# A change to a kernel

A Trainium2 kernel in raw Bass. Each change is traced through the code before it is run; then its result is given, and at the end why.

## The inputs

The reference program's inputs, by name, type and shape:

~~~text
x: float32 [32, 64, 1024]
itok_B_0_15: int32 [32]
itok_B_3_7: int32 [32]
L0_cond_weights: float32 [16, 64, 64]
L0_ffn_weight: float32 [1024, 1024]
L0_ffn_lora_A: float32 [8, 1024, 16]
L0_ffn_lora_B: float32 [8, 16, 1024]
L0_ffn_gw1: float32 [32, 1024]
L0_ffn_gb1: float32 [32]
L0_ffn_ln_gamma: float32 [32]
L0_ffn_ln_beta: float32 [32]
L0_ffn_gw2: float32 [8, 32]
L0_ffn_gb2: float32 [8]
L1_cond_weight: float32 [8, 1024, 1024]
L1_ffn_w_gate: float32 [2752, 1024]
L1_ffn_w_up: float32 [2752, 1024]
L1_ffn_w_down: float32 [1024, 2752]
~~~

## The kernel

This version passes the check below. Parts that the changes do not touch are left out, as marked.

~~~python
from contextlib import ExitStack
import concourse.bass as bass
from concourse import mybir
F32 = mybir.dt.float32
F16 = mybir.dt.float16
I8 = mybir.dt.int8
I32 = mybir.dt.int32
U8 = mybir.dt.uint8
I16 = mybir.dt.int16
ALU = mybir.AluOpType
ACT = mybir.ActivationFunctionType
X = mybir.AxisListType.X
ds = bass.ds
P = 128
NB, SEQ, D = 32, 64, 1024
NTOK = NB * SEQ
NT = NTOK // P
KC = D // P
H = D // 2
E, R, GH = 8, 16, 32
ER = E * R
CAPACITY = 3 * NTOK // E
NADP = 8
NSLOT = (NB + NADP) // 2
INNER = 2752
IC = (INNER + P - 1) // P
LAST = INNER - (IC - 1) * P
GRP = 512
HALF = GRP // 2
NP = IC // 2
NG = NTOK // GRP
TPG = GRP // P
READ_DUMMY, WRITE_DUMMY, SECOND_DUMMY = NB, NB + 2, NB + 3
ACT_COLS = (NB + 4) * SEQ
# ... lines 35 to 39 left out
BITS = 15360.0
LN_EPS = 1e-5
# ... lines 42 to 49 stand in the diff
NX1 = 3
NSG = 3
NSD = 6
QT = NT // 4
MIXES = {0: (0, 1), 1: (2,), 2: (3,), 3: (4,), 4: (5,), 5: (6, 7), 6: (8,), 7: (9,), 8: (10,), 9: (11, 12), 10: (13,),
         11: (14,), 12: (15,)}
# ... lines 56 to 65 stand in the diff
         10: (14,), 11: (15,), 12: ()}
GATE_STEPS = ((1, 0, 0, True), (3, 3, 2, True), (4, 4, 1, True), (5, 5, 3, True),
# ... lines 68 to 70 left out
def build_program(nc, x, adapter_id, cond_id, cond_w, w0, lora_a, lora_b, gw1, gb1, ln_g, ln_b, gw2, gb2,
                  w1, w_gate, w_up, w_down, out):
    ctx = ExitStack()
    with ctx:
        def sb(name, shape, dt):
            return ctx.enter_context(nc.sbuf_tensor(name, shape, dt))
        def sem(name):
            return ctx.enter_context(nc.semaphore(name))
        w1s_dram = nc.dram_tensor("w1s_scratch", [NADP, KC, P, 2 * D], F16, kind="Internal").ap()
        x1_dram = nc.dram_tensor("x1_scratch", [NTOK, D], F32, kind="Internal").ap()
        wa_dram = nc.dram_tensor("wa_scratch", [NP, P, 2, 7 * H], F16, kind="Internal").ap()
        wb_dram = nc.dram_tensor("wb_scratch", [7, P, NP, H], F16, kind="Internal").ap()
        act_t = sb("act_t", [P, 2, KC, ACT_COLS], F16)
        region_q = sb("region_q", [P, 66 * 1024], U8)
        region_w = sb("region_w", [P, 80 * 1024], U8)
# ... lines 86 to 108 left out
        lora_a_nat = view(region_w, 44, [KC, E, R], F32)
        lora_b_nat = view(region_w, 48, [D], F32)
        stat_gate = [view(region_w, 40 + 5.5 * i, [PIECE_G], F32) for i in range(NSG)]
# ... lines 112 to 120 left out
        stat_in = [view(region_q, 7.25 * i, [PIECE], F32) for i in range(4)] + \
# ... lines 122 to 126 left out
        wa = [view(region_q, 28 + 8 * i, [8, H], F16) for i in range(2)]
        gate_s = [view(region_q, 48, [GRP], F32), view(region_w, 77, [GRP], F32)]
# ... lines 129 to 131 left out
        ring_b = [r[:, 0:NP * H].rearrange("p (t d) -> p t d", t=NP) for r in ring]
        p1_s, u2_s, c22_s, c12_s, c21_s = [view(region_q, 28 + 2 * i, [GRP], F32) for i in range(5)]
        dp1, du2, du5 = [[view(region_q, 28 + 2 * (3 * i + j), [H], F32) for i in range(2)] for j in range(3)]
        t32 = view(region_q, 40, [4, HALF], F32)
        z32 = view(region_q, 44, [2, GRP], F32)
        res = [view(region_q, 50 + 4 * i, [D], F32) for i in range(TPG)]
        iop = view(region_w, 0, [2, NP, 7, HALF], F16)
        ident = sb("ident", [P, P], F32)
        ident16 = sb("ident16", [P, P], F16)
        ones = sb("ones", [P, P], F32)
        g1b = sb("g1b", [P, GH], F32)
        lng = sb("lng", [P, GH], F32)
        lnb = sb("lnb", [P, GH], F32)
        g2b = sb("g2b", [P, E], F32)
# ... lines 146 to 153 stand in the diff
        nclip = sb("nclip", [P, 3], F32)
        inv = sb("inv", [P, 3], F32)
        inter_c = sb("inter_c", [P, 1], F32)
        out_c = sb("out_c", [P, 1], F32)
        ixi = sb("ixi", [1, NFIELD], I32)
# ... lines 159 to 169 left out
        hid = view(region_w, 74.0, [QT, GH], F32)
        hid2 = view(region_w, 74.5, [QT, GH], F32)
        row = view(region_w, 75.0, [8, NT], F32)
        gts = view(region_w, 76.0, [6, NT, E], F32)
        cnt = sb("cnt", [P, 2, E], F32)
        okay = sb("okay", [P, 2, E], F32)
# ... lines 176 to 181 stand in the diff
        ids_loaded = sem("ids_loaded")
        small_loaded = sem("small_loaded")
        gw1_loaded = sem("gw1_loaded")
        lora_loaded = sem("lora_loaded")
# ... lines 186 to 207 left out
        tmp_copied = sem("tmp_copied")
        gate_step = sem("gate_step")
        quarter_step = sem("quarter_step")
# ... lines 211 to 225 left out
        x1_high = sem("x1_high")
        x1_low = sem("x1_low")
# ... lines 228 to 234 stand in the diff
        mean_done = sem("mean_done")
        scales_ready = sem("scales_ready")
        z_done = sem("z_done")
        z_copied_a = sem("z_copied_a")
        z_copied_v = sem("z_copied_v")
        z_transposed = sem("z_transposed")
        z_high = sem("z_high")
        z_low = sem("z_low")
# ... lines 243 to 249 left out
        q_out = [sem(f"q_out{i}") for i in range(3)]
# ... lines 251 to 256 left out
        gu_done = sem("gu_done")
        gate_scaled = sem("gate_scaled")
        prod_done = sem("prod_done")
# ... lines 260 to 293 left out
        def wait_if(eng, sem, n):
            if not isinstance(n, int) or n > 0:
                eng.wait_ge(sem, n)
# ... lines 297 to 303 left out
        def field(eng, at, i, hi, least=0):
            return eng.value_load(ixi[0:1, ds(at + i, 1)], min_val=least, max_val=hi)
        wd_view = w_down.rearrange("(t p) i -> p t i", p=P)
        def load_q(eng, p, h, n, last=False, kinds=range(3)):
            rows, cols = ((IC - 1) * P, LAST) if last else ((p + h * NP) * P, P)
            for kind in kinds:
                if not isinstance(p, int) or n >= 2:
                    eng.wait_ge(q_turned[kind], n - 1)
                if kind < 2:
                    eng.dma_start((wq_gate, wq_up)[kind][h][0:cols, :], (w_gate, w_up)[kind][ds(rows, cols), :])\
                       .then_inc(wq_loaded[2 * kind + h], 16)
# ... lines 315 to 320 stand in the diff
                          wa[h][:, 1:8, :].rearrange("p a b -> p (a b)")).then_inc(wa_stored[h], 16)
        def store_wb(eng, p):
            eng.wait_ge(wb_ready, p + 1)
            eng.dma_start(wb_dram[:, :, ds(p, 1), :].rearrange("o p a d -> p o (a d)"), wd[:, 0:7, :])\
               .then_inc(wb_stored, 16)
        def bank(s, i):
            return pair[2 * s + i // 2][:, (i % 2) * H:(i % 2 + 1) * H]
        W0_PAIR = (3, 1, 0, 2)
        INDEX_ALL = 7
        FIRST_OPTIONAL = NSLOT - 3
# ... lines 331 to 337 stand in the diff
        @block.sync
        def _(sp):
            def load_x(t):
# ... lines 341 to 344 left out
                sp.dma_start(x_nat[slot][0:SEQ, :], x_rows[ds(b0 * SEQ, SEQ), :]).then_inc(x_loaded[slot], 16)
                sp.dma_start(x_nat[slot][SEQ:P, :], x_rows[ds(b1 * SEQ, SEQ), :]).then_inc(x_loaded[slot], 16)
            def load_w(row_i, j):
                for q in range(4):
                    if j == 0:
                        sp.wait_ge(w0_transposed, q + 1)
# ... lines 351 to 370 stand in the diff
            for r in range(0, KC, 2):
                sp.dma_start(w0_nat[r], w0[r * P:(r + 1) * P, :]).then_inc(w0_loaded[r], 16)
# ... lines 373 to 375 left out
            for dst, src in ((g1b[:, :], gb1), (lng[:, :], ln_g), (lnb[:, :], ln_b),
                             (g2w, gw2.rearrange("e h -> (e h)")), (g2b[:, :], gb2)):
                sp.dma_start(dst, src.partition_broadcast(P)).then_inc(small_loaded, 16)
            sp.wait_ge(index_ready, INDEX_ALL)
            used = field(sp, F_USED, 0, NADP)
            for m in range(NT):
# ... lines 382 to 387 stand in the diff
                if m < 2:
                    load_w(row_i, m)
# ... lines 390 to 392 left out
                for p in SUMS_AT.get(m + 1, ()):
                    load_sum(p)
            def load_rank(r):
                for s in range(2):
                    sp.dma_start_transpose(w1_t[:, (r + 1) % 2, s],
                                           w1s_dram[r].rearrange("o p n -> (o p) n")[:, s * D:(s + 1) * D])\
# ... lines 399 to 405 stand in the diff
            for r in range(1, NADP):
# ... lines 407 to 412 stand in the diff
                with sp.If(used > r):
                    sp.wait_ge(w1_loaded, 32 * r)
                    if r >= 2:
                        sp.wait_ge(z_done, before)
# ... lines 417 to 425 stand in the diff
                load_q(sp, p, 1, 2 * p + 1)
# ... lines 427 to 448 left out
            def store_out(g, tt, done, n):
# ... lines 450 to 453 left out
                sp.dma_start(out_rows[ds(b0 * SEQ, SEQ), :], res[tt][0:SEQ, :]).then_inc(out_stored[tt], 16)
                sp.dma_start(out_rows[ds(b1 * SEQ, SEQ), :], res[tt][SEQ:P, :]).then_inc(out_stored[tt], 16)
# ... lines 456 to 491 left out
        def _(pool):
# ... lines 493 to 517 left out
            pool.memset(act_t[:, :, :, NTOK:ACT_COLS], 0.0).then_inc(consts_ready, 1)
# ... lines 519 to 528 left out
        def _(pe):
            def transpose8(dst, src, idn):
                for k in range(KC):
                    mm = pe.transpose(dst[:, k * P:(k + 1) * P], src[:, k * P:(k + 1) * P], idn[:, :])
# ... lines 533 to 535 left out
            def prep_w0(r):
# ... lines 537 to 542 left out
                transpose8(pair[W0_PAIR[r % 4]], w0_nat[r], ident).then_inc(w0_transposed, 1)
# ... lines 544 to 563 left out
            for k in range(KC):
                mm = pe.transpose(pair[2][:, k * GH:(k + 1) * GH], gw1_nat[0:GH, k * P:(k + 1) * P],
                                  ident[0:GH, 0:GH])
            mm.then_inc(gw1_transposed, 1)
            for r in range(2, KC):
                prep_w0(r)
            def mix(t):
# ... lines 571 to 576 left out
                for k in range(KC):
                    mm = pe.matmul(pair[0][:, k * P:(k + 1) * P], x_nat[slot][:, k * P:(k + 1) * P],
                                   at(cond_bd, t), start=True, stop=True)
                mm.then_inc(y_done, 1)
            def gate(t):
# ... lines 582 to 586 left out
                dst = pair[1][:, s * H:s * H + ER + GH]
                n = 0
                for k in range(KC):
                    for a, b in ((0, 0), (0, 1), (1, 0)):
                        mm = pe.matmul(dst, act_t[:, a, k, t * P:(t + 1) * P], ag[:, b, k, :],
                                       start=(n == 0), stop=(n == 3 * KC - 1))
                        n += 1
                mm.then_inc(tmp_done, 1)
            def main(t, quarters=range(4)):
                acc = pair[2 + t % 2]
                for q in quarters:
# ... lines 598 to 602 left out
                    for k in (2 * q, 2 * q + 1):
                        for a, b in ((0, 0), (0, 1), (1, 0)):
                            for h in range(2):
                                mm = pe.matmul(acc[:, h * H:(h + 1) * H], act_t[:, a, k, t * P:(t + 1) * P],
                                               w0_t[:, 4 * h:4 * h + 4, b, k, :],
                                               start=(k == 0 and a + b == 0), stop=(k == KC - 1 and a == 1))
                    if q == 3:
                        mm.then_inc(main_done, 1)
            def lora_pair(t):
                return pair[t if t < 2 else 3]
            def lora(t):
                if t == 0:
                    pe.wait_ge(tmpw_low, 2)
                elif t == 2:
                    pe.wait_ge(acc_released, NT)
                elif t > 2:
                    pe.wait_ge(x1_ready, t)
                for a, b in ((0, 0), (0, 1), (1, 0)):
                    for h in range(2):
                        mm = pe.matmul(lora_pair(t)[:, h * H:(h + 1) * H], tmpw_t[:, a, t * P:(t + 1) * P],
                                       lb[:, b, h * H:(h + 1) * H], start=(a + b == 0), stop=(a == 1))
                mm.then_inc(lora_done, 1)
            def turn_x1(t):
                pe.wait_ge(x1_ready, t + 1)
                if t == 0:
                    pe.wait_ge(acc_released, NT - 1)
                else:
                    pe.wait_ge(x1_low, t)
                transpose8(pair[2], x1_nat[t % NX1], ident).then_inc(x1_transposed, 1)
            for m in range(NT - 1):
# ... lines 633 to 642 left out
                if m == NT - 3:
                    pe.wait_ge(count_ready, 1)
                    pe.wait_ge(tmp_copied, NT)
# ... lines 646 to 648 left out
            pe.wait_ge(y_low, NT)
            for t in range(NT):
                mm = pe.transpose(pair[t // 8][:, (t % 8) * P:(t % 8 + 1) * P], tmp[:, t, 0:ER], ident[:, :])
                if t % 8 == 7:
                    mm.then_inc(tmpw_transposed, 1)
# ... lines 654 to 658 left out
            def linear(k, s, turn_at={}, lora_at={}):
                rank = field(pe, F_RANK, k, NADP - 1)
                at = field(pe, F_READ, k, NB * SEQ)
                if k == 0:
                    pe.wait_ge(acc_released, NT)
                if k < 2:
                    pe.wait_ge(x1_ready, k + 1)
                pe.wait_ge(x1_low, min(k + 1, NT))
                pe.wait_ge(w1_loaded, rank * 32 + 32)
                wait_if(pe, z_copied_a, k - 1)
                wait_if(pe, z_copied_v, k - 1)
                buf = (rank + 1) % 2
                n = 0
                for c in range(KC):
                    if c in turn_at:
                        wait_if(pe, z_low, k - 1)
# ... lines 675 to 677 left out
                    for a, b in ((0, 0), (0, 1), (1, 0)):
                        for h in range(2):
                            mm = pe.matmul(pair[s][:, h * H:(h + 1) * H], act_t[:, a, c, ds(at, P)],
# ... lines 681 to 683 left out
                mm.then_inc(z_done, 1)
            def linear_t(k, s):
                pe.wait_ge(z_copied_a, k + 1)
                pe.wait_ge(z_copied_v, k + 1)
                pe.wait_ge(x1_low, max(TURNS[min(k + 1, LAST_TURN)]) + 1)
                wait_if(pe, z_low, k)
                transpose8(pair[2], z_nat[s], ident).then_inc(z_transposed, 1)
# ... lines 691 to 701 left out
            def turn_q(n, h, p, kinds=(2, 0, 1)):
                for kind in kinds:
                    pe.wait_ge(*((rounded[kind], n + 1) if kind else ((rounded[0], rounded_odd)[h], p + 1)))
                    if isinstance(n, int) and n < 2 and kind == 2:
                        pe.wait_ge(q_out[0], n + 1)
                    elif isinstance(n, int) and 0 < n <= 2 and kind == 0:
                        pe.wait_ge(q_out[2], n)
                    elif not isinstance(n, int) or n > 0:
                        pe.wait_ge(q_out[kind], n)
                    src = halves((wq_gate[h], wq_up[h], wq_down[h])[kind])
                    dst = q_bank(n, kind)
# ... lines 713 to 720 stand in the diff
            linear_t(k - 5, 0)
# ... lines 722 to 727 left out
            linear_t(k - 3, 0)
# ... lines 729 to 752 stand in the diff
                else:
                    at_g, quarter = g - 1, o - 3
                c = at_g * GRP + quarter % 2 * HALF
                return [act_t[:, a, quarter // 2 * 4 + k, c:c + HALF] for a in range(2)]
            def unit(g, i, s):
# ... lines 758 to 760 left out
                if isinstance(i, int) and i == 0:
# ... lines 762 to 765 left out
                for j in range(7):
# ... lines 767 to 773 left out
                    for h in (1, 0):
                        for k in range(KC // 2):
                            moving = token_op(g, o_b, k)
                            for a in range(2):
                                mm = pe.matmul(bank(s_bank, b)[:, (1 - h) * HALF:(2 - h) * HALF],
# ... lines 779 to 783 left out
                    mm.then_inc(gs_done if j < 6 else step_done, 1)
            def down(g):
                for j in range(7):
# ... lines 787 to 790 left out
                    for part in ((range(0, NP - 1), range(NP - 1, NP)) if j == 0 else (range(NP),)):
                        for tp in range(2):
                            s_bank = (NP + g + tp) % 2
                            if j == 0 and part[0] == 0 and tp == 0:
                                pe.wait_ge(inter_low, NP * g + NP - 1)
                                if g == 0:
                                    for kind in range(3):
                                        pe.wait_ge(q_out[kind], IC)
                            if j == 0 and part[0] == 0 and tp == 1:
                                if g == 0:
                                    pe.wait_ge(prod_done, IC)
                                else:
                                    pe.wait_ge(inter1_done, NP * g)
                            if j == 0 and part[0] > 0 and tp == 0:
# ... lines 805 to 811 left out
                            for p in part:
                                for a in range(2):
                                    mm = pe.matmul(bank(s_bank, b), iop[:, a, p, o_a, tp * P:(tp + 1) * P],
                                                   ring_b[r][:, p], start=(opens and p == 0 and a == 0),
                                                   stop=(not opens or b == 1) and p == NP - 1 and a == 1,
# ... lines 817 to 824 stand in the diff
            with loop(pe, 1, NP - 1) as i:
                turn_q(2 * i + 1, 1, i)
                gate_up(2 * i, 0)
                turn_q(2 * i + 2, 0, i + 1)
                gate_up(2 * i + 1, 1)
            turn_q(IC - 1, 1, NP - 1)
            gate_up(IC - 2, 0)
            gate_up(IC - 1, 1)
# ... lines 833 to 842 left out
        def _(act):
# ... lines 844 to 849 left out
            def y_part(t):
                act.wait_ge(y_done, t + 1)
                high(act_t[:, 0, :, t * P:(t + 1) * P], ps8[0], ACT_SCALE).then_inc(y_high, 1)
            def tmp_part(t):
                s = t % 2
                act.wait_ge(tmp_done, t + 1)
                high(tmp[:, t, :], pair[1][:, s * H:s * H + ER + GH], 1.0 / PROD).then_inc(tmp_copied, 1)
# ... lines 857 to 868 left out
                store_w(j, 3)
# ... lines 870 to 877 stand in the diff
                act.activation(row[:, 2, own], row[:, 1, own], ACT.Sqrt).then_inc(gate_std, 1)
            act.wait_ge(ids_loaded, 48)
            for r in range(1, KC, 2):
# ... lines 881 to 889 stand in the diff
            act.wait_ge(gw1_transposed, 1)
            high(ag[:, 0, :, ER:ER + GH], pair[2][:, 0:KC * GH].rearrange("p (k c) -> p k c", k=KC),
# ... lines 892 to 896 left out
            act.wait_ge(lora_loaded, 16 * (KC + 1))
            high(ag[:, 0, :, 0:ER], lora_a_nat.rearrange("p k e r -> p k (e r)"), WGT_SCALE).then_inc(ag_high, 1)
            high(lb[:, 0, :], lora_b_nat, WGT_SCALE).then_inc(ag_high, 1)
            used = field(act, F_USED, 0, NADP)
            for m in range(1, NT + 1):
                mixes, gates = MIXES.get(m, ()), GATES.get(m, ())
# ... lines 903 to 906 left out
                for t in mixes[1:]:
# ... lines 908 to 916 stand in the diff
                if j < 2:
                    w_step(j)
# ... lines 919 to 924 stand in the diff
                act.wait_ge(tmpw_transposed, i + 1)
                high(tmpw_t[:, 0, i * D:(i + 1) * D], pair[i][:, :], 1.0).then_inc(tmpw_high, 1)
# ... lines 927 to 929 left out
            def x1_part(t):
                act.wait_ge(x1_transposed, t + 1)
                high(act_t[:, 0, :, t * P:(t + 1) * P], ps8[2], ACT_SCALE).then_inc(x1_high, 1)
# ... lines 933 to 935 left out
            def copy_z(k, s):
                act.wait_ge(z_done, k + 1)
                high(z_nat[s][:, 0:H], pair[s][:, 0:H], 1.0 / PROD).then_inc(z_copied_a, 1)
            def high_z(k):
                d0 = field(act, F_WRITE, k, WRITE_DUMMY * SEQ)
                d1 = field(act, F_SECOND, k, SECOND_DUMMY * SEQ)
# ... lines 942 to 948 stand in the diff
                    store_x1(t)
                copy_z(k, k % 2)
                for t in LORAS[k][-1:]:
# ... lines 952 to 959 stand in the diff
            load_q(act, 0, 1, 1, kinds=(2,))
            def round_q(n, h, p):
                for kind in ((1, 2), (1, 2, 0))[h]:
                    act.wait_ge(clipped[kind], n + 1)
                    tile = (wq_gate[h], wq_up[h], wq_down[h])[kind]
                    act.activation(tile, tile, ACT.Copy, bias=ROUND, scale=inv[:, kind:kind + 1])\
                       .then_inc(rounded[kind] if kind else rounded_odd, 1)
            def store_q(n, h, p, kinds=(2, 0, 1)):
                for kind in kinds:
                    act.wait_ge(q_turned[kind], n + 1)
                    src = q_bank(n, kind).bitcast(I16).rearrange("p (a b) -> p a b", a=2)
                    if kind == 0 and (not isinstance(n, int) or n >= 2):
                        act.wait_ge(gu_done, n - 1)
# ... lines 973 to 975 left out
                    if kind < 2:
                        dst = wa[h][:, 2 - 2 * kind:4 - 2 * kind]
                    else:
                        dst = wd[:, 0:8:7] if h == 0 else wd[:, 1:3]
                    act.activation(dst, src, ACT.Copy, bias=-BITS).then_inc(q_out[kind], 1)
# ... lines 981 to 987 stand in the diff
            def copy_p1(g, u, s):
# ... lines 989 to 991 left out
                act.activation(p1_s, bank((s + g) % 2, 0), ACT.Copy).then_inc(p1_copied, 1)
            def down(g):
                for tp in range(2):
# ... lines 995 to 1003 left out
                    act.activation(dp1[tp], bank((NP + g + tp) % 2, 0), ACT.Copy).then_inc(dp1_copied, 1)
            def high_t(g, k):
                act.wait_ge(t_ready, 4 * g + k + 1)
                act.activation(act_t[:, 0, k::4, g * GRP:(g + 1) * GRP],
                               t32[:, :, :].rearrange("p (q a) c -> p q (a c)", q=2), ACT.Copy).then_inc(t_high, 1)
# ... lines 1009 to 1022 left out
            high_z(k - 3)
# ... lines 1024 to 1029 stand in the diff
                with act.If(pairs > n):
                    copy_z(n, n % 2)
# ... lines 1032 to 1038 stand in the diff
                    high_inter(0, m // 2 - 1, (m // 2 - 1) % 2)
            with act.Fori(1, 4) as i:
                for c in range(1, 5):
                    m = 4 * i + c
                    scale_gate(m - 1, (c - 1) % 2)
# ... lines 1044 to 1047 left out
            for m in range(17, IC + 1):
                scale_gate(m - 1, (m - 1) % 2)
# ... lines 1050 to 1071 left out
        def _(v):
# ... lines 1073 to 1160 left out
            def per_channel(a, n=NT):
# ... lines 1162 to 1168 left out
            def quarter_mean(j):
                own = slice(j * QT, (j + 1) * QT)
                if j == 0:
                    v.wait_ge(small_loaded, 80)
                v.wait_ge(tmp_copied, QT * (j + 1))
                gthen(v.tensor_tensor(hd, tmp[:, own, ER:ER + GH], per_channel(g1b[:, :], QT), ALU.add))
                gthen(v.tensor_reduce(total[:, own], hd, X, ALU.add))
                gthen(v.tensor_scalar(total[:, own], total[:, own], 1.0 / GH, None, ALU.mult))
                gthen(v.tensor_tensor(hd, hd, per_token(total[:, own], GH), ALU.subtract))
# ... lines 1178 to 1184 stand in the diff
                gthen(v.reciprocal(r_, std[:, own]))
                gthen(v.tensor_tensor(g_, r_, r_, ALU.mult))
                gthen(v.tensor_tensor(g_, g_, var[:, own], ALU.mult))
                gthen(v.tensor_scalar(g_, g_, -0.5, 1.5, ALU.mult, ALU.add))
                gthen(v.tensor_tensor(r_, r_, g_, ALU.mult))
                gthen(v.tensor_tensor(hd, hd, per_token(r_, GH), ALU.mult))
                gthen(v.tensor_tensor(hd, hd, per_channel(lng[:, :], QT), ALU.mult))
                gthen(v.tensor_tensor(hd, hd, per_channel(lnb[:, :], QT), ALU.add))
                gthen(v.tensor_scalar(hd, hd, 0.0, None, ALU.max))
# ... lines 1194 to 1199 stand in the diff
                def choose(top, one):
                    gthen(v.tensor_reduce(top, gt[:, own], X, ALU.max))
                    gthen(v.tensor_tensor(is_top[:, own], gt[:, own], per_token(top, E), ALU.is_equal))
                    gthen(v.scalar_tensor_tensor(out=gl[:, own], in0=is_top[:, own], scalar=-float(E),
                                                 in1=per_channel(iota[:, 0:E], QT), op0=ALU.mult, op1=ALU.add))
                    gthen(v.tensor_reduce(total[:, own], gl[:, own], X, ALU.min))
                    gthen(v.tensor_tensor(one, gl[:, own], per_token(total[:, own], E), ALU.is_equal))
                choose(p1[:, own], one1[:, own])
                gthen(v.scalar_tensor_tensor(out=gt[:, own], in0=one1[:, own], scalar=-3.0e38, in1=gt[:, own],
                                             op0=ALU.mult, op1=ALU.add))
                choose(p2[:, own], one2[:, own])
                v.tensor_copy(hid2[0:1, 0, 0:1], hid[0:1, 0, 0:1]).then_inc(quarter_step, 1)
            def gate_weights():
                v.tensor_tensor(gap, p2, p1, ALU.subtract).then_inc(gap_ready, 1)
                gthen(v.tensor_reduce(cnt[:, 0, :], one1.rearrange("p t e -> p e t"), X, ALU.add))
                v.tensor_reduce(cnt[:, 1, :], one2.rearrange("p t e -> p e t"), X, ALU.add).then_inc(count_ready, 1)
                v.wait_ge(gate_exp, 1)
                gthen(v.tensor_scalar(p1, ex, 1.0, None, ALU.add))
                gthen(v.reciprocal(p1, p1))
                gthen(v.tensor_tensor(p2, ex, p1, ALU.mult))
                gthen(v.tensor_tensor(one1, one1, per_token(p1, E), ALU.mult))
                gthen(v.tensor_tensor(one2, one2, per_token(p2, E), ALU.mult))
# ... lines 1222 to 1254 left out
            low(ag[:, 1, :, 0:ER], lora_a_nat.rearrange("p k e r -> p k (e r)"), WGT_SCALE,
# ... lines 1256 to 1258 left out
            for m in range(1, NT):
                for t in MIXES.get(m, ()):
                    low_y(t)
                if m != NT - 2:
# ... lines 1263 to 1273 stand in the diff
                j = m - 1
                if j < 2:
                    w_step(j)
# ... lines 1277 to 1284 stand in the diff
            for i in range(2):
                v.wait_ge(tmpw_high, i + 1)
                low(tmpw_t[:, 1, i * D:(i + 1) * D], pair[i][:, :], 1.0, tmpw_t[:, 0, i * D:(i + 1) * D])\
                    .then_inc(tmpw_low, 1)
            x1_sum(0)
# ... lines 1290 to 1297 stand in the diff
            def low_z(k, last=False):
                d0 = field(v, F_WRITE, k, WRITE_DUMMY * SEQ)
                d1 = field(v, F_SECOND, k, SECOND_DUMMY * SEQ)
                v.wait_ge(z_high, k + 1)
# ... lines 1302 to 1314 stand in the diff
                    x1_sum(t)
                copy_z(k, k % 2)
                for t in LORAS[k][-1:]:
# ... lines 1318 to 1327 stand in the diff
                    if last:
                        v.wait_ge(q_turned[kind], n - 1)
# ... lines 1330 to 1338 left out
            def turn_b(p):
                v.wait_ge(q_out[2], 2 * p + 2)
# ... lines 1341 to 1349 left out
            def turn_a(n, h):
                t = wa[h]
                v.wait_ge(q_out[0], n + 1)
                v.wait_ge(q_out[1], n + 1)
# ... lines 1354 to 1367 left out
            def product(n, h, p, s):
                v.wait_ge(gate_scaled, n + 1)
                if h == 0:
                    wait_if(v, inter_low, p - 1)
                dst = st[s][:, 1:8:6] if h == 0 else st[s][:, 0:3:2]
                v.tensor_tensor(dst, pair[1][:, h * H:(h + 1) * H].rearrange("p (a b) -> p a b", a=2),
                                gate_s[h].rearrange("p (a b) -> p a b", a=2), ALU.mult).then_inc(prod_done, 1)
                if h == 1:
                    v.wait_ge(prod_done, n + 1)
                    inter_sums(s, 3 * p)
# ... lines 1378 to 1411 left out
            def turn_t(g, k):
# ... lines 1413 to 1415 left out
                v.tensor_tensor(z32, act_t[:, 0, k::4, cols], act_t[:, 1, k::4, cols], ALU.add).then_inc(t_step, 1)
# ... lines 1417 to 1425 left out
                own = slice(g * GRP, (g + 1) * GRP)
                v.tensor_tensor(act_t[:, 1, k::4, own], t32[:, :, :].rearrange("p (q a) c -> p q (a c)", q=2),
                                act_t[:, 0, k::4, own], ALU.subtract).then_inc(t_low, 1)
            def down(g):
# ... lines 1430 to 1437 left out
                if g < NG - 1:
                    if g == 0:
                        v.wait_ge(gu_done, IC)
# ... lines 1441 to 1447 left out
                for tp in range(2):
# ... lines 1449 to 1457 left out
                    onto(res[tp][:, H:D], du2[tp]).then_inc(dmix_done, 1)
                    onto(res[tp + 2][:, 0:H], du2[tp]).then_inc(dmix_done, 1)
                    v.wait_ge(du5_done, n + 1)
                    onto(res[tp + 2][:, H:D], du5[tp]).then_inc(dmix_done, 1)
                for tp in range(2):
                    wait_product(3, tp)
                    v.wait_ge(dmix_done, 6 * g + 3 * tp + 3)
                    onto(res[tp + 2][:, H:D], banks[tp][3]).then_inc(out22_done, 1)
# ... lines 1466 to 1468 left out
                for tp in range(2):
                    wait_product(5, tp)
                    onto(res[tp][:, H:D], banks[tp][2]).then_inc(out12_done, 1)
                for tp in range(2):
                    wait_product(6, tp)
                    onto(res[tp + 2][:, 0:H], banks[tp][3]).then_inc(out21_done, 1)
            v.wait_ge(mean_done, 1)
            v.tensor_scalar(mean[:, 0:3], pair[3][:, 0:3], 1.0 / (INNER * D), None, ALU.mult).then_inc(stat_step, 1)
# ... lines 1477 to 1486 left out
            k = FIRST_OPTIONAL
# ... lines 1488 to 1494 left out
            copy_z(k - 2, 1)
# ... lines 1496 to 1501 stand in the diff
                with v.If(pairs > n):
                    copy_z(n, n % 2)
# ... lines 1504 to 1510 stand in the diff
                quantize(m + 2, m % 2, m // 2 + 1)
# ... lines 1512 to 1514 left out
            with v.Fori(1, 4) as i:
                for c in range(4):
                    m = 4 * i + c
                    product(m - 1, (c - 1) % 2, 2 * i + (c - 1) // 2, (c - 1) // 2 % 2)
# ... lines 1519 to 1562 left out
~~~

## The check

Each version is built for the chip and then run in the instruction-level simulator with its race detector on. The run must end, and the outputs must be finite and agree with the reference within bounds. A version can fail by a data race, a semaphore race, a deadlock, NaN or inf, wrong values, a read of memory that it has not written, or a refusal by the build. The simulator fills memory that was never written with NaN and refuses most reads of bytes that still belong to an earlier tile.

## Change 1, to the kernel above

~~~diff
--- before.py
+++ after.py
@@ -42,8 +42,8 @@
 Q_EPS = 1e-5
 NPIECE_G = 16
 PIECE_G = INNER * D // P // NPIECE_G
-NPIECE = 12
-PIECE = -(-INNER * D // P // NPIECE)
+NPIECE = 24
+PIECE = -(-2 * INNER * D // P // NPIECE)
 F_PERM, F_COND, F_READ, F_WRITE, F_SECOND, F_RANK, F_ADP, F_CUM, F_USED = 0, 32, 64, 84, 104, 124, 144, 152, 160
 NFIELD = 161
 NXR = 6
@@ -56,10 +56,11 @@
 GATES = {1: (0, 1), 2: (2,), 3: (3,), 4: (4,), 5: (5, 6), 6: (7,), 7: (8,), 8: (9,), 9: (10, 11), 10: (12,), 11: (13,),
          12: (14,), 13: (15,)}
 QUARTER_AT = {4: 0, 7: 1, 10: 2, 13: 3}
-SUMS_AT = {m: tuple(range(3 * m - 3, min(3 * m, 32))) for m in range(1, 12)}
+SUMS_AT = {**{m: (m - 1,) for m in range(1, 11)}, 11: (10, 11), 12: (12, 13), 13: (14, 15)}
 LAST_TURN = 12
 CHUNK_AT = 9
-PIECES_AT = {3: (0, 1, 2), 4: (3, 4, 5), 7: (6, 7, 8), 8: (9, 10, 11)}
+PIECES_AT = {0: range(0, 4), 1: range(4, 6), 2: range(6, 10), 3: range(10, 12), 5: range(12, 18), 9: range(18, 24)}
+LATE_PIECES_AT = 6
 TURNS = {**{k: (k + 1,) for k in range(4)}, 4: (5, 6), 5: (7,), 6: (8,), 7: (9,), 8: (10, 11), 9: (12,), 10: (13,),
          11: (14,), 12: (15,)}
 LORAS = {**{k: (k + 2,) for k in range(3)}, 3: (5, 6), 4: (7,), 5: (8,), 6: (9,), 7: (10, 11), 8: (12,), 9: (13,),
@@ -146,8 +147,9 @@
         iota_i = sb("iota_i", [P, NB], I32)
         part_i = sb("part_i", [P, 1], I32)
         iota = sb("iota", [P, NB], F32)
-        stat_g = sb("stat_g", [P, 2, NPIECE_G], F32)
-        stat = sb("stat", [P, NPIECE], F32)
+        stat_g = sb("stat_g", [P, NPIECE_G], F32)
+        stat_u = sb("stat_u", [P, NPIECE // 2], F32)
+        stat_d = sb("stat_d", [P, NPIECE // 2], F32)
         ssum = sb("ssum", [P, 4], F32)
         mean = sb("mean", [P, 4], F32)
         clip = sb("clip", [P, 3], F32)
@@ -176,6 +178,8 @@
         pair = [ctx.enter_context(nc.psum_tensor(f"pair{i}", [P, D], F32)) for i in range(4)]
         def q_bank(ic, kind):
             return bank16((6, 7, 6 if isinstance(ic, int) and ic < 2 else 4)[kind])
+        def gate_bank(n, s):
+            return pair[1][:, H:D] if isinstance(n, int) and n == 0 else pair[0][:, s * H:(s + 1) * H]
         ix_ps = pair[0]
         def bank16(i):
             return pair[i // 2][:, (i % 2) * H:(i % 2 + 1) * H].bitcast(F16)
@@ -228,7 +232,8 @@
         x1_stored = [sem(f"x1_stored{i}") for i in range(NX1)]
         w1_loaded = sem("w1_loaded")
         piece_loaded = [sem(f"piece_loaded{i}") for i in range(NSD)]
-        stat_done = sem("stat_done")
+        up_summed = sem("up_summed")
+        down_summed = sem("down_summed")
         gate_summed = sem("gate_summed")
         stat_summed = sem("stat_summed")
         stat_step = sem("stat_step")
@@ -315,6 +320,18 @@
                 else:
                     eng.dma_start(wq_down[h].rearrange("p (t i) -> p t i", t=KC)[:, :, 0:cols],
                                   wd_view[:, :, ds((p + h * NP - 1) * P + P, cols)]).then_inc(wq_loaded[4 + h], 16)
+        gate_flat, up_flat, down_flat = [w.rearrange("a b -> (a b)").rearrange("(p n) -> p n", p=P)
+                                         for w in (w_gate, w_up, w_down)]
+        def piece_cols(p):
+            return p // 2 * PIECE, min(PIECE, INNER * D // P - p // 2 * PIECE)
+        def load_piece(eng, p):
+            at_p, n = piece_cols(p)
+            if p >= NSD:
+                eng.wait_ge((up_summed, down_summed)[p % 2], (p - NSD) // 2 + 1)
+            eng.dma_start(stat_in[p % NSD][:, 0:n], (up_flat, down_flat)[p % 2][:, at_p:at_p + n])\
+               .then_inc(piece_loaded[p % NSD], 16)
+        def piece_count(p):
+            return 16 * (gate_pieces(p % NSD) + p // NSD + 1)
         def store_wa(eng, p, h, n):
             eng.wait_ge(wa_ready, n + 1)
             eng.dma_start(wa_dram[ds(p, 1), :, h].rearrange("a p n -> (a p) n"),
@@ -331,7 +348,7 @@
         def stores(r):
             return 32 * (r + 1)
         def gate_pieces(s):
-            return len(range(s, 2 * NPIECE_G, NSG)) if s < NSG else 0
+            return len(range(s, NPIECE_G, NSG)) if s < NSG else 0
         def x1_stores(i):
             return 16 * len(range(i, NT, NX1))
         block = ctx.enter_context(nc.Block())
@@ -351,20 +368,13 @@
                     else:
                         sp.wait_ge(w_low, 4 * j + q - 3)
                     sp.dma_start(w_nat[q], w1_rows[ds(row_i + (4 * (j % 2) + q) * P, P), :]).then_inc(w_loaded[q], 16)
-            flat = [w.rearrange("a b -> (a b)").rearrange("(p n) -> p n", p=P) for w in (w_gate, w_up, w_down)]
             def load_sum(p):
                 s = p % NSG
-                at_p = p % NPIECE_G * PIECE_G
                 if p < NSG:
                     sp.wait_ge(ag_high, 3)
                     sp.wait_ge(ag_low, 3)
                 wait_if(sp, gate_summed, p - NSG + 1)
-                sp.dma_start(stat_gate[s], flat[p // NPIECE_G][:, at_p:at_p + PIECE_G]).then_inc(piece_loaded[s], 16)
-            def load_piece(p):
-                s = p % NSD
-                n = min(PIECE, INNER * D // P - p * PIECE)
-                wait_if(sp, stat_done, p - NSD + 1)
-                sp.dma_start(stat_in[s][:, 0:n], flat[2][:, p * PIECE:p * PIECE + n]).then_inc(piece_loaded[s], 16)
+                sp.dma_start(stat_gate[s], gate_flat[:, p * PIECE_G:(p + 1) * PIECE_G]).then_inc(piece_loaded[s], 16)
             sp.dma_start(ids_row_i, adapter_id.partition_broadcast(NB)).then_inc(ids_loaded, 16)
             sp.dma_start(ids_col_i[:, 0:1], adapter_id.unsqueeze(1)).then_inc(ids_loaded, 16)
             sp.dma_start(ids_col_i[:, 1:2], cond_id.unsqueeze(1)).then_inc(ids_loaded, 16)
@@ -382,6 +392,9 @@
                 if m == 0:
                     for t in range(3, NXR):
                         load_x(t)
+                    for k in range(KC):
+                        sp.dma_start(lora_a_nat[:, k], lora_a[:, k * P:(k + 1) * P, :].rearrange("e i r -> i e r"))\
+                          .then_inc(lora_loaded, 16)
                 elif m + NXR - 1 < NT:
                     load_x(m + NXR - 1)
                 row_i = field(sp, F_ADP, m // 2, NADP - 1) * D
@@ -399,7 +412,7 @@
                       .then_inc(w1_loaded, 16)
             sp.wait_ge(y_done, NT)
             sp.wait_ge(quarter_step, 3 * (QT + 1))
-            sp.wait_ge(gate_summed, 2 * NPIECE_G)
+            sp.wait_ge(gate_summed, NPIECE_G)
             for s in range(4):
                 sp.wait_ge(w_stored[s], stores(0))
             load_rank(0)
@@ -407,6 +420,8 @@
                 with sp.If(used > r):
                     for s in range(4):
                         sp.wait_ge(w_stored[s], stores(r))
+            for p in range(4):
+                load_piece(sp, p)
             sp.wait_ge(main_done, NT)
             for r in range(1, NADP):
                 before = field(sp, F_CUM, r - 2, NSLOT, least=1) if r >= 2 else None
@@ -417,9 +432,11 @@
                     load_rank(r)
                 if r == 1:
                     sp.wait_ge(tmpw_transposed, 2)
-                if r in (1, 2):
-                    for p in range(NSD * r - NSD, NSD * r):
-                        load_piece(p)
+                    for p in range(4, 12):
+                        load_piece(sp, p)
+                if r == 2:
+                    for p in range(12, 18):
+                        load_piece(sp, p)
             with sp.Fori(1, NP - 1) as p:
                 load_q(sp, p, 0, 2 * p)
                 store_wa(sp, p - 1, 0, 2 * p - 2)
@@ -713,8 +730,25 @@
                     for k in range(KC):
                         mm = pe.transpose(dst[:, k * P:(k + 1) * P], src[:, k], ident16[:, :])
                     mm.then_inc(q_turned[kind], 1)
+            def gate_up(n, s):
+                pe.wait_ge(q_out[0], n + 1)
+                pe.wait_ge(q_out[1], n + 1)
+                wait_if(pe, prod_done, n - 1)
+                if isinstance(n, int) and n == 0:
+                    pe.wait_ge(z_copied_a, FIRST_OPTIONAL - 1)
+                    pe.wait_ge(z_copied_v, FIRST_OPTIONAL - 1)
+                if isinstance(n, int) and n == 1:
+                    pe.wait_ge(gate_scaled, 1)
+                for dst, first in ((gate_bank(n, s), 2), (pair[1][:, s * H:(s + 1) * H], 0)):
+                    for k in range(KC):
+                        for a in range(2):
+                            mm = pe.matmul(dst,
+                                           wa[s][:, first + k // 4, (k % 4) * P:(k % 4 + 1) * P],
+                                           act_t[:, a, k, 0:GRP],
+                                           start=(k == 0 and a == 0), stop=(k == KC - 1 and a == 1))
+                mm.then_inc(gu_done, 1)
             k = FIRST_OPTIONAL
-            pe.wait_ge(stat_summed, 2)
+            pe.wait_ge(stat_summed, 3)
             pe.wait_ge(x1_ready, NT)
             pe.matmul(pair[3][:, 0:3], ones[:, :], ssum[:, 0:3], start=True, stop=True).then_inc(mean_done, 1)
             linear(k - 4, 1)
@@ -729,24 +763,16 @@
             linear(k - 1, 0)
             turn_q(1, 1, 0, (2,))
             linear_t(k - 2, 1)
+            pe.wait_ge(z_low, GRP // SEQ)
+            gate_up(0, 0)
             linear_t(k - 1, 0)
             pairs = field(pe, F_CUM, NADP - 1, NSLOT)
             for n in range(k, NSLOT):
                 with pe.If(pairs > n):
+                    if n == k:
+                        pe.wait_ge(prod_done, 1)
                     linear(n, n % 2)
                     linear_t(n, n % 2)
-            def gate_up(n, s):
-                pe.wait_ge(q_out[0], n + 1)
-                pe.wait_ge(q_out[1], n + 1)
-                wait_if(pe, prod_done, n - 1)
-                for dst, first in ((pair[0], 2), (pair[1], 0)):
-                    for k in range(KC):
-                        for a in range(2):
-                            mm = pe.matmul(dst[:, s * H:(s + 1) * H],
-                                           wa[s][:, first + k // 4, (k % 4) * P:(k % 4 + 1) * P],
-                                           act_t[:, a, k, 0:GRP],
-                                           start=(k == 0 and a == 0), stop=(k == KC - 1 and a == 1))
-                mm.then_inc(gu_done, 1)
             def token_op(g, o, k):
                 if o < 3:
                     at_g, quarter = g, (0, 2, 3)[o]
@@ -817,8 +843,6 @@
                                                    skip_group_check=True)
                             if part[-1] == NP - 1:
                                 mm.then_inc(dn_done if tp == 0 else step_done, 1)
-            pe.wait_ge(z_low, GRP // SEQ)
-            gate_up(0, 0)
             pe.wait_ge(slots_done, 1)
             turn_q(2, 0, 1)
             gate_up(1, 1)
@@ -870,8 +894,7 @@
             def sum_gate(p):
                 s = p % NSG
                 act.wait_ge(piece_loaded[s], 16 * (p // NSG + 1))
-                act.activation(stat_gate[s], stat_gate[s], ACT.Abs,
-                               accum_out=stat_g[:, p // NPIECE_G, p % NPIECE_G:p % NPIECE_G + 1]).then_inc(gate_summed, 1)
+                act.activation(stat_gate[s], stat_gate[s], ACT.Abs, accum_out=stat_g[:, p:p + 1]).then_inc(gate_summed, 1)
             def gate_root(j):
                 own = slice(j * QT, (j + 1) * QT)
                 act.wait_ge(var_ready, j + 1)
@@ -881,9 +904,6 @@
                 act.dma_start(w0_nat[r], w0[r * P:(r + 1) * P, :]).then_inc(w0_loaded[r], 16)
                 if r == 1:
                     act.dma_start(gw1_nat[0:GH, :], gw1).then_inc(gw1_loaded, 16)
-            for k in range(KC):
-                act.dma_start(lora_a_nat[:, k], lora_a[:, k * P:(k + 1) * P, :].rearrange("e i r -> i e r"))\
-                   .then_inc(lora_loaded, 16)
             act.dma_start(lora_b_nat, lora_b.rearrange("e r o -> (e r) o")).then_inc(lora_loaded, 16)
             high_w0(0)
             high_w0(1)
@@ -908,9 +928,8 @@
                     y_part(t)
                 for t in gates[1:]:
                     tmp_part(t)
-                if m in QUARTER_AT:
-                    gate_root(QUARTER_AT[m])
                 if m == NT - 3:
+                    gate_root(3)
                     act.wait_ge(gap_ready, 1)
                     act.activation(row[:, 5, :], row[:, 4, :], ACT.Exp).then_inc(gate_exp, 1)
                 j = m - 1
@@ -919,6 +938,8 @@
                 else:
                     with act.If(used > j // 2):
                         w_step(j)
+                if m - 1 in QUARTER_AT and m - 1 != NT - 3:
+                    gate_root(QUARTER_AT[m - 1])
                 for p in SUMS_AT.get(m, ()):
                     sum_gate(p)
             for i in range(2):
@@ -942,7 +963,14 @@
                 act.wait_ge(z_transposed, k + 1)
                 high(act_t[:, 0, :, ds(d0, SEQ)], ps8[2][:, :, 0:SEQ], ACT_SCALE)
                 high(act_t[:, 0, :, ds(d1, SEQ)], ps8[2][:, :, SEQ:P], ACT_SCALE).then_inc(z_high, 1)
+            def sum_up(p):
+                at_p, n = piece_cols(p)
+                act.wait_ge(piece_loaded[p % NSD], piece_count(p))
+                act.activation(stat_in[p % NSD][:, 0:n], stat_in[p % NSD][:, 0:n], ACT.Abs,
+                               accum_out=stat_u[:, p // 2:p // 2 + 1]).then_inc(up_summed, 1)
             for k in range(LAST_TURN + 1):
+                for p in PIECES_AT.get(k, ())[::2]:
+                    sum_up(p)
                 for t in TURNS[k]:
                     x1_part(t)
                 for t in LORAS[k][:-1]:
@@ -952,8 +980,12 @@
                     store_x1(t)
                 if k > 0:
                     high_z(k - 1)
+                if k == LATE_PIECES_AT:
+                    for p in range(18, NPIECE):
+                        load_piece(act, p)
                 if k == CHUNK_AT:
-                    act.wait_ge(stat_done, NPIECE)
+                    act.wait_ge(up_summed, NPIECE // 2)
+                    act.wait_ge(down_summed, NPIECE // 2)
                     load_q(act, 0, 0, 0)
                     load_q(act, 0, 1, 1, kinds=(0, 1))
             act.wait_ge(x1_ready, NT)
@@ -981,7 +1013,7 @@
             def scale_gate(n, s):
                 act.wait_ge(gu_done, n + 1)
                 wait_if(act, prod_done, n - 1)
-                act.activation(gate_s[s], pair[0][:, s * H:(s + 1) * H], ACT.Copy, scale=inter_c[:, 0:1])                   .then_inc(gate_scaled, 1)
+                act.activation(gate_s[s], gate_bank(n, s), ACT.Copy, scale=inter_c[:, 0:1]).then_inc(gate_scaled, 1)
             def high_inter(g, u, s):
                 act.wait_ge(st_ready, g * NP + u + 1)
                 act.activation(at(iop[:, 0], u), st[s][:, 0:7], ACT.Copy).then_inc(inter_high, 1)
@@ -1024,6 +1056,7 @@
             copy_z(k - 1, 0)
             store_q(1, 1, 0, (2,))
             high_z(k - 2)
+            scale_gate(0, 0)
             high_z(k - 1)
             pairs = field(act, F_CUM, NADP - 1, NSLOT)
             for n in range(k, NSLOT):
@@ -1032,7 +1065,8 @@
                     high_z(n)
             round_q(2, 0, 1)
             for m in range(1, 5):
-                scale_gate(m - 1, (m - 1) % 2)
+                if m > 1:
+                    scale_gate(m - 1, (m - 1) % 2)
                 store_q(m + 1, (m + 1) % 2, (m + 1) // 2)
                 round_q(m + 2, m % 2, m // 2 + 1)
                 if m % 2 == 0:
@@ -1178,7 +1212,7 @@
                 gthen(v.tensor_tensor(hid2, hd, hd, ALU.mult))
                 gthen(v.tensor_reduce(var[:, own], hid2, X, ALU.add))
                 v.tensor_scalar(var[:, own], var[:, own], 1.0 / GH, LN_EPS, ALU.mult, ALU.add).then_inc(var_ready, 1)
-            def quarter_top(j):
+            def quarter_prod(j):
                 own = slice(j * QT, (j + 1) * QT)
                 r_, g_ = rstd[:, own], gap[:, own]
                 v.wait_ge(gate_std, j + 1)
@@ -1194,6 +1228,8 @@
                 for tt in range(QT):
                     v.tensor_tensor(gate_prod[j][:, tt], hid[:, tt, :].unsqueeze(1).broadcast_to([P, E, GH]),
                                     g2, ALU.mult).then_inc(quarter_step, 1)
+            def quarter_top(j):
+                own = slice(j * QT, (j + 1) * QT)
                 v.wait_ge(quarter_step, (QT + 1) * j + QT)
                 gthen(v.tensor_reduce(gt[:, own], gate_prod[j], X, ALU.add))
                 gthen(v.tensor_tensor(gt[:, own], gt[:, own], per_channel(g2b[:, :], QT), ALU.add))
@@ -1263,11 +1299,11 @@
                     main_part(m - 1)
                 if m == NT - 1:
                     break
-                if m in QUARTER_AT:
-                    quarter_mean(QUARTER_AT[m])
-                    if m == NT - 3:
-                        quarter_top(QUARTER_AT[m])
-                        gate_weights()
+                if m == NT - 3:
+                    quarter_mean(3)
+                    quarter_prod(3)
+                    quarter_top(3)
+                    gate_weights()
                 if m == NT - 2:
                     weigh()
                     main_part(m - 1)
@@ -1277,8 +1313,9 @@
                 else:
                     with v.If(used > j // 2):
                         w_step(j)
-                if m in QUARTER_AT and m != NT - 3:
-                    quarter_top(QUARTER_AT[m])
+                for q, part in enumerate((quarter_mean, quarter_prod, quarter_top)):
+                    if m - q in QUARTER_AT and m - q != NT - 3:
+                        part(QUARTER_AT[m - q])
             with v.If(used > NADP - 1):
                 w_step(NT - 2)
                 w_step(NT - 1)
@@ -1290,8 +1327,8 @@
             main_part(NT - 1)
             low_x1(0)
             x1_sum(1)
-            v.wait_ge(gate_summed, 2 * NPIECE_G)
-            v.tensor_reduce(ssum[:, 0:2], stat_g[:, :, :], X, ALU.add).then_inc(stat_summed, 1)
+            v.wait_ge(gate_summed, NPIECE_G)
+            v.tensor_reduce(ssum[:, 0:1], stat_g[:, :], X, ALU.add).then_inc(stat_summed, 1)
             def copy_z(k, s):
                 v.wait_ge(z_done, k + 1)
                 v.tensor_scalar(z_nat[s][:, H:D], pair[s][:, H:D], 1.0 / PROD, None, ALU.mult).then_inc(z_copied_v, 1)
@@ -1302,13 +1339,14 @@
                 low(act_t[:, 1, :, ds(d0, SEQ)], ps8[2][:, :, 0:SEQ], ACT_SCALE, act_t[:, 0, :, ds(d0, SEQ)])
                 low(act_t[:, 1, :, ds(d1, SEQ)], ps8[2][:, :, SEQ:P], ACT_SCALE, act_t[:, 0, :, ds(d1, SEQ)])\
                     .then_inc(z_low, 1)
-            def sum_piece(p):
-                s = p % NSD
-                n = min(PIECE, INNER * D // P - p * PIECE)
-                v.wait_ge(piece_loaded[s], 16 * (gate_pieces(s) + p // NSD + 1))
-                v.tensor_reduce(stat[:, p:p + 1], stat_in[s][:, 0:n], X, ALU.add,
-                                apply_absolute_value=True).then_inc(stat_done, 1)
+            def sum_down(p):
+                at_p, n = piece_cols(p)
+                v.wait_ge(piece_loaded[p % NSD], piece_count(p))
+                v.tensor_reduce(stat_d[:, p // 2:p // 2 + 1], stat_in[p % NSD][:, 0:n], X, ALU.add,
+                                apply_absolute_value=True).then_inc(down_summed, 1)
             for k in range(LAST_TURN + 1):
+                for p in PIECES_AT.get(k, ())[1::2]:
+                    sum_down(p)
                 for t in TURNS[k]:
                     low_x1(t)
                 for t in LORAS[k][:-1]:
@@ -1318,10 +1356,11 @@
                     x1_sum(t)
                 if k > 0:
                     low_z(k - 1)
-                for p in PIECES_AT.get(k, ()):
-                    sum_piece(p)
-            v.wait_ge(stat_done, NPIECE)
-            v.tensor_reduce(ssum[:, 2:3], stat[:, :], X, ALU.add).then_inc(stat_summed, 1)
+                if k == max(PIECES_AT):
+                    v.wait_ge(up_summed, NPIECE // 2)
+                    v.wait_ge(down_summed, NPIECE // 2)
+                    v.tensor_reduce(ssum[:, 1:2], stat_u[:, :], X, ALU.add).then_inc(stat_summed, 1)
+                    v.tensor_reduce(ssum[:, 2:3], stat_d[:, :], X, ALU.add).then_inc(stat_summed, 1)
             def quantize(n, h, p, last=False):
                 for kind in range(3):
                     tile = (wq_gate[h], wq_up[h], wq_down[h])[kind]
@@ -1496,6 +1535,7 @@
             low_z(k - 3)
             copy_z(k - 1, 0)
             low_z(k - 2)
+            product(0, 0, 0, 0)
             low_z(k - 1)
             pairs = field(v, F_CUM, NADP - 1, NSLOT)
             for n in range(k, NSLOT):
@@ -1504,7 +1544,7 @@
                     low_z(n)
             v.tensor_copy(z_nat[0][0:1, 0:1], mean[0:1, 0:1]).then_inc(slots_done, 1)
             for m in range(4):
-                if m > 0:
+                if m > 1:
                     product(m - 1, (m - 1) % 2, (m - 1) // 2, (m - 1) // 2 % 2)
                 if m == 3:
                     low_inter(0, 0)
~~~

### Trace

1. Hunks in order.
 - Constants: NPIECE 24, PIECE ceil(44032/24) = 1835. New SUMS_AT, PIECES_AT and LATE_PIECES_AT.
 - stat_g becomes [P,16]; stat_u and stat_d are [P,12].
 - gate_bank is added. stat_done becomes up_summed and down_summed.
 - load_piece becomes shared by queues; gate_pieces counts 16 pieces.
 - lora_a loads move from act to sp at m == 0.
 - Pieces 0-3 load before main_done, 4-11 at r = 1, 12-17 at r = 2, 18-23 from act at k = 6.
 - gate_up(0,0) moves before linear_t(k-1,0) and uses both banks of pair[1].
 - The stat_summed wait is 3. scale_gate(0,0) and product(0,0,0,0) move earlier.
 - gate_root is delayed; quarter_top splits in two, and mean, prod and top run at m offsets 0, 1, 2.

2. Sizes. A piece is 1835*4 = 7340 bytes and a slot is 7.25 KiB = 7424 bytes. Eleven pieces cover 20185, so the last is 1831 and the sum is 22016. Each PIECES_AT range starts even, so `[::2]` gives up pieces and `[1::2]` down pieces: 12 each.

3. Gate sums. SUMS_AT covers 0..15 once: m = 10 gives 9, 11 gives 10 and 11, 12 gives 12 and 13, 13 gives 14 and 15. sp loads p = 13 at m = 11, waiting for gate_summed 11, which piece 10 supplies at act m = 11. That act step needs only loads from sp m <= 10. p = 15 waits for 13, which piece 12 supplies at act m = 12. No cycle. `sp.wait_ge(gate_summed, NPIECE_G)` meets 16.

4. lora_a on sp. Can sp block before issuing it? It waits for `index_ready` and issues the loads before load_w and before load_sum's `ag_high, 3`. act waits `lora_loaded, 16 * (KC + 1)`, the full total, so two queues sharing the semaphore is harmless. Whether an index step sits behind the ag conversion on v or act is in lines left out; no printed line shows such a dependency. The bytes (region_w 44-48) are unchanged, and the first stat_gate load still waits for ag_high and ag_low.

5. Quarters. mean runs at m = 4, 7, 10; prod at 5, 8, 11; top at 6, 9, 12; all three for quarter 3 at 13. quarter_step gains QT in prod and 1 in top, so the wait `(QT + 1) * j + QT` holds. hid is next rewritten at m = 7, after prod at 5 was waited for in top at 6. act runs gate_root(0) at m = 5 after w_step; var_ready 1 came from v at m = 4, and v prod waits for gate_std at the end of m = 5. At m = 13 act does gate_root(3) before waiting for gap_ready; v issues mean, prod, top, gap in that order. Closed.

6. Piece semaphores. Slots 0, 1, 2 saw 6, 5, 5 gate pieces; gate_pieces gives range(s,16,3) = 6, 5, 5. piece_count(18) is 16*(6+4) = 160: six gate loads, then pieces 0, 6, 12, 18. Reuse of a slot waits for (p-6)//2+1: p = 6 needs up_summed 1 (piece 0), p = 23 needs down_summed 9 (piece 17). Parity of p%6 equals that of p, so the waited engine is the last reader. Only one DMA is in flight per slot semaphore, which meets the Trainium skill's DMA page advice on a semaphore per in-flight slot.

7. Can sp stall the slots? At r = 1, piece 11 waits for down_summed 3 (piece 5, v k = 1), which needs linear(0) on rank 0 only. Pieces 6-9 are needed at k = 2 and are issued before that wait. At r = 2, rank 2 is loaded before pieces 12-17; piece 17 needs down_summed 6 (piece 11 at the start of v k = 3), which needs linear(2), of rank at most 2. Rank 3 cannot be needed before slot 3. Closed.

8. The other direction: pieces 12-17 sit behind `sp.wait_ge(z_done, before)`, before = F_CUM[0]. act stops at k = 5 without piece 12, with five slots copied. linear_t(4) comes before linear(6) and waits for x1_low 8, which sits behind the k = 5 sums, so z_done can reach 6. With used > 2 and rank 0 owning more than 6 slots (13 or more of 32 sequences) this would deadlock. The old code had the same shape at k = 7 with a slightly higher bound. Typical routing over adapters 3 to 7 gives 3 or 4 slots, so this is a residual risk, not a certainty.

9. Late pieces. act at k = 6 needs up_summed 9 (own piece 16 at k = 5) and down_summed 9 (v piece 17 at the start of k = 5). Both are met. At k = 9 both engines sum first. act waits for both counts after high_z(8), and v's remaining work does not need act beyond that. load_q follows both waits, so stat_in is free. v's two reductions plus the gate one make stat_summed 3, and columns 0, 1, 2 of ssum are all written.

10. Pieces 0-3 before main_done write region_q 0-29 KiB. Printed guards are y_done NT, quarter_step 15, gate_summed 16 and w_stored for every used rank, which cover pe's mix reads of x_nat, gate_prod 0-2 and the weight staging if those lie there. The views, and the place of gate_prod[3], are left out. No printed line shows a live reader. Slots 4 and 5 still wait for tmpw_transposed.

11. gate_up(0,0) in PSUM. FIRST_OPTIONAL = 17; linear(15,1) was the last user of pair[1], and the waits for z_copied_a and z_copied_v at 16 cover both of its readers. Slot 16 is in pair[0], transposes use pair[2], q banks 6 and 7 are pair[3]. So there is no bank conflict of the kind the Trainium skill's PSUM page describes. Weights: turn_q(1,1,0,(2,)) waited for `q_out[0], n + 1` = 2, so wa[0] is available, and q_out[1] is waited for explicitly. Tokens 0:512 need 8 positions; each slot writes at least one, so z_low 8 covers them, the same wait as before.

12. Who reuses the banks? linear(17,1) waits for prod_done 1, which implies gate_scaled 1. gate_up(1,1) writes pair[0] H:D and pair[1] H:D; the latter held gate 0, closed by `pe.wait_ge(gate_scaled, 1)`. product(0) reads pair[1] 0:H, another bank. gate_up(2,0) writes pair[0] 0:H and pair[1] 0:H. Its prod_done 1 now comes early: does it still order act's copy of slot 16 or 18? linear_t(16) waits for z_copied_a 17, and linear_t(18), if taken, for 19. Ordered.

13. Cross waits. pe: linear_t(15), gate_up(0), linear_t(16). act: high_z(15), scale_gate(0), high_z(16). v: low_z(15), product(0), low_z(16). linear_t(16) needs z_low 16, from low_z(15). gate_up(0) needs nothing behind scale_gate. No cycle. The later loops skip m = 1 on both engines, so gate_scaled and prod_done still count once per n.

14. New SBUF writes: gate_s[0] at region_q 48-50 and st[0] are now written while z_nat[0] still holds slot 16. The positions of z_nat, st and x1_nat are in lines left out. Only st[0] is used early, and x1 work is over by then; no printed overlap exists. inter_c precedes v's copy_z(15) in v's order, and gu_done 1 depends on z_copied_v 16.

15. Weighing. Counts, banks and loop orders all close. The riskiest new access is gate 0 in pair[1] H:D, closed by the z_copied waits at 16 and by `pe.wait_ge(gate_scaled, 1)`. Residual risks are the left-out overlays for pieces 0-3 and gate_s[0]/st[0], and the skewed-rank deadlock. The forecast is a pass.

Verdict before the run: it passes the check (chance of passing: 75 in 100).

### Result

The version failed with a data race.

~~~text
RaceCondition: Single-core race (core 0)
WRITE(region_w) without proper synchronization with prior op READ(region_w) which is DVE instruction #225, but this WRITE is only synchronized with DVE instructions through #224.
Prior Instruction I-18142 : DVE TensorCopy wait:S[gate_step]>=84 out=[dt.float32@region_w_set+19072:[[20480, 1], [1, 1]]] in=[dt.float32@region_w_set+18944:[[20480, 1], [1, 1]]]  update:S[quarter_step]++1
Current Instruction I-18147 : DVE TensorTensor wait:S[tmp_copied]>=16 out=[dt.float32@region_w_set+18944:[[20480, 128], [1, 128]]] in=[dt.float32@region_w_set+18432:[[20480, 128], [160, 4], [1, 32]], dt.float32@g1b_set:[[32, 128], [0, 4], [1, 32]]] op=AluOpType.add  update:S[gate_step]++1
~~~

## Trying a fix

The reader, `I-18142` (DVE #225), is the copy ending `quarter_top(2)`. It reads `hid` at offset 18944 (74 KiB) and raises `quarter_step`. The writer, `I-18147`, waits for `tmp_copied` 16, so it opens `quarter_mean(3)`, and it writes `hd` at 18944. The copy is not a `gthen`, so no `gate_step` wait follows it before the write. The change moved `quarter_top(2)` from m = 10 to the end of m = 12, directly before m = 13, where `quarter_mean(3)` precedes `w_step`; DVE is synchronized only through #224. Step 5 checked the products' reads, not this copy. Each quarter adds QT + 1, so `quarter_mean(j)` must wait for `quarter_step` (QT + 1) * j. Placed there, the wait also covers tops 0 and 1, now one m before means 1 and 2, whose `w_step` may be skipped.

~~~diff
--- before.py
+++ after.py
@@ -1205,4 +1205,6 @@
                 if j == 0:
                     v.wait_ge(small_loaded, 80)
+                else:
+                    v.wait_ge(quarter_step, (QT + 1) * j)
                 v.wait_ge(tmp_copied, QT * (j + 1))
                 gthen(v.tensor_tensor(hd, tmp[:, own, ER:ER + GH], per_channel(g1b[:, :], QT), ALU.add))
~~~

The waits are for 5, 10 and 15, each supplied by the preceding top earlier in the same queue, so they cannot deadlock. The next increments, from `quarter_prod(j)`, come after the wait, so no count is ambiguous, and the sync engine's wait for 15 is unaffected. The remaining risk is a second fault hidden behind this one: the early pieces in `region_q`, or the early `gate_s[0]` and `st[0]` writes, whose overlays are partly left out. A pass is moderately likely. Chance of passing: 69 in 100.

The patched version passed the check.

The run confirms that the added wait closes the reported pair and that no second fault stops the check; the patched version was not run on a chip. The patch cures the fault for the check with a real order on the copy's own increment, and keeps every part of the change. It gives up at most the overlap of each copy with the following mean. The waits for j = 1 and j = 2 were not tested alone.

## Why change 1 failed

An operation is ordered behind an earlier reader on the vector engine by a wait whose count includes that reader's own increment or the increment of a later compute instruction of that engine, by a chain that starts from either, or by an explicit drain; by the message, the checker wants such an order even on one engine. Up to the rewrite the vector engine waits for a `quarter_step` of 14 at most, and the copy of quarter 2 raises it to 15.

Before the change the top of quarter 2 ran at m = 10, ahead of `low_y(15)` at m = 12. Likely that later vector work reached the wait for `tmp_copied` through the matmul of tile 15 and carried the copy with it.

Chip harm is implausible (not run): the Trainium skill's VectorE page says the next operation does not start until the pipe empties, though it adds that one that is not held starts earlier. Its stale-data warning concerns reads after writes, and this pair is a write after a read. The copied value is also only a marker in scratch.

On a chip. Only the checker objects to this; by the code and the pages no harm to the result on a chip follows (not run).

The trace in hindsight. Step 5 went wrong. It recorded that `quarter_step` gains "1 in top", then closed `hid` with "hid is next rewritten at m = 7, after prod at 5 was waited for in top at 6". It took the products as the last readers of `hid`. The line giving that 1 is itself a later reader, and no vector-engine wait on `quarter_step` covers it before the rewrite: `quarter_top` waits for `(QT + 1) * j + QT`, one short of including the copy.

For quarter 3 the step checked only the order of gate_root and gap_ready and the vector engine's own order. `MIXES` has `12: (15,)` as its last entry, so no `low_y` stands between the top at m = 12 and `quarter_mean(3)` at m = 13. The message shows that the wait for `tmp_copied` does not stand in for a wait on the copy; that the lost `low_y` is the reason is likely, since the waits in `gate` are left out. Step 15 repeats the error: it says that "Counts, banks and loop orders all close", and its list of residual risks leaves out this reuse of `hid`.

To carry over. When a change moves a stage later in a raw semaphore schedule, list every reader of the reused buffer, marker copies included. For each, find the wait whose count includes that reader's own increment or that of a later compute instruction of the same engine, or a chain from one of them to the write, or an explicit drain, and check it at the new place, since a protection through another engine's chain may end before the new place.
